# A change to a kernel

A Trainium2 kernel in raw Bass. Each change is traced through the code before it is run; then its result is given, and at the end why.

## The inputs

From the reference program:

~~~python
kernel_name = 'mk_decoder_preln_d1_seqx_r4_7cb0f6'
~~~

The reference program's inputs, by name, type and shape:

~~~text
x: float32 [2, 1024, 256]
ctx_768: float32 [2, 77, 192]
L0_attn_Wq: float32 [256, 256]
L0_attn_bq: float32 [256]
L0_attn_Wk: float32 [256, 256]
L0_attn_bk: float32 [256]
L0_attn_Wv: float32 [256, 256]
L0_attn_bv: float32 [256]
L0_attn_Wo: float32 [256, 256]
L0_attn_bo: float32 [256]
L0_attn_Wrf: float32 [1, 16, 16, 64]
L0_xattn_Wq: float32 [256, 256]
L0_xattn_bq: float32 [256]
L0_xattn_Wk: float32 [192, 256]
L0_xattn_bk: float32 [256]
L0_xattn_Wv: float32 [192, 256]
L0_xattn_bv: float32 [256]
L0_xattn_Wo: float32 [256, 256]
L0_xattn_bo: float32 [256]
L0_ffn_w_q: float32 [256, 512]
L0_ffn_w_k: float32 [256, 512]
L0_ffn_w_gate: float32 [256, 64]
L0_ffn_value_experts: float32 [8, 8, 256, 64]
L0_ffn_output_experts: float32 [8, 8, 64, 256]
~~~

## The kernel

This version passes the check below. Parts that the changes do not touch are left out, as marked.

~~~python
import concourse.bass as bass
from concourse import mybir
from contextlib import ExitStack
def decoder_layer(nc: bass.Bass, d, out: bass.AP):
    fp32 = mybir.dt.float32
    fp32r = mybir.dt.float32r
    bf16 = mybir.dt.bfloat16
    u32 = mybir.dt.uint32
    ALU = mybir.AluOpType
    ACT = mybir.ActivationFunctionType
    AX = mybir.AxisListType
    ACROSS_MAX = bass.bass_isa.ReduceOp.max
    P = 128
    B, S, D = d["x"].shape
    TT = S // P
    CH = 512
    NC = S // CH
    TC = CH // P
    DA = D // P
    HALF = P // 2
    H1, HD1, NF = 16, 16, 64
    V1W = HD1 + 1
    PAIRS1 = H1 // 2
    WIN = 3 * 2 * V1W
    EPS_LN = 1e-5
    H2, HD2 = 8, 32
    DCP, SKV = d["ctxT"].shape[0], d["ctxT"].shape[2] // B
    V2W = HD2 + 1
    K2 = H2 * SKV
    K2C = -(-K2 // P)
    K2L = K2 - (K2C - 1) * P
    FIRST2 = [c * P // SKV for c in range(K2C)]
    HEADS2 = [(min((c + 1) * P, K2) - 1) // SKV + 1 - FIRST2[c] for c in range(K2C)]
    WIDE2 = max(HEADS2) * V2W
    SCALE2 = float(HD2) ** -0.5
    H3, HD3, E3 = 8, 64, 8
    PAIRS3 = H3 // 2
    SCALE3 = float(HD3) ** -0.5
    HK = H3 * HD3
    G = H3 * E3
    BLOCKS = [(c, j) for c in range(NC) for j in range(TC * (c + 1))]
    NB = len(BLOCKS)
    NEP = E3 * PAIRS3
    RING = 4
    LAG = 2
    SLOTS = 2
    AHEAD = 3
    ctx = ExitStack()
    with ctx:
        def sb(name, shape, dt=fp32):
            return ctx.enter_context(nc.sbuf_tensor(name, shape, dt))
        X = sb("X", [P, B, TT, D])
        WkT, WqT, WvT, WoT = (sb(n, [P, DA, D]) for n in ("WkT", "WqT", "WvT", "WoT"))
        W0 = sb("W0", [P, DA, H1 // DA * NF])
        W2q, W2o = sb("W2q", [P, DA, D]), sb("W2o", [P, DA, D])
        Wg = sb("Wg", [P, DA, 96])
# ... lines 57 to 69 left out
        neg = sb("neg", [P, 2, P], bf16)
        kblk = sb("kblk", [P, B, DA, 4 * SKV])
        vblk = sb("vblk", [P, B, K2C, WIDE2])
        xT = sb("xT", [P, DA, S])
# ... lines 74 to 78 left out
        rstd = sb("rstd", [P, 2, 1])
        top = sb("top", [P, 2, H1])
        rc = sb("rc", [P, 2, H1])
        N1_at = lambda k: min(max(0, k - 1), PAIRS1 - 3) * 2 * V1W
        REGION = 15960
        region = sb("region", [P, REGION])
        at = [0]
        def view(words):
            v = region[:, at[0]:at[0] + words]
            at[0] += words
            assert at[0] <= REGION, at
            return v
        W2k = view(2 * D)[0:DCP].rearrange("p (i n) -> p i n", i=2)
        W2v = view(2 * D)[0:DCP].rearrange("p (i n) -> p i n", i=2)
        ctxT = view(2 * B * SKV)[0:DCP].rearrange("p (i n) -> p i n", i=2)
        v2 = expert[0:SKV, 0:B * H2 * V2W].rearrange("p (b h w) -> p b h w", b=B, h=H2)
        bv2 = view(D)
        neg_f = view(2 * P).rearrange("p (i s) -> p i s", i=2)
        at[0] = 0
        E1 = view(TT * H1 * NF).rearrange("p (t n) -> p t n", t=TT)
        kqT = view(DA * S).rearrange("p (a s) -> p a s", a=DA)
        phi_all = view(2 * H1 * NF)
        phi = phi_all.rearrange("p (i n) -> p i n", i=2)
        kk = phi_all.rearrange("p (a s) -> p a s", a=DA)
        V1_all = view((TT - 1) * H1 * V1W + (PAIRS1 - 1) * 2 * V1W + WIN)
        V1 = V1_all[:, 0:TT * H1 * V1W].rearrange("p (t h w) -> p t h w", t=TT, h=H1)
        mk_all = view(TT * H1)
        mk = mk_all.rearrange("p (t h) -> p t h", t=TT)
        ak_all = view(TT * H1)
        ak = ak_all.rearrange("p (t h) -> p t h", t=TT)
        ak_top = view(H1)
        k_max = view(H1)
        N1w = view(PAIRS1 * WIN).rearrange("p (k w) -> p k w", k=PAIRS1)
        at[0] = 5 * 1024
        cx = view(2 * D).rearrange("p (i n) -> p i n", i=2)
        cxT = view(2 * DA * P).rearrange("p (i a s) -> p i a s", i=2, a=DA)
        phT = view(2 * H1 * NF).rearrange("p (i n) -> p i n", i=2)
        at[0] = 0
        V3 = view(TT * PAIRS3 * 3 * HD3).rearrange("p (t a k) -> p t a k", t=TT, a=PAIRS3)
# ... lines 118 to 121 left out
        PT = view(RING * CH).rearrange("p (n s) -> p n s", n=RING)
        after = at[0]
        at[0] = shared
        g3, gw, one = (view(TT * G).rearrange("p (t h e) -> p t h e", t=TT, h=H3) for _ in range(3))
        gidx = view(TT * H3).rearrange("p (t h) -> p t h", t=TT)
        at[0] = after
        raw = view(2 * S).rearrange("p (i s) -> p i s", i=2)
        MO = 4
        mo = raw.rearrange("p i (k s) -> p (i k) s", s=CH)
        mo_hi, mo_lo = (v.rearrange("p a (k s) -> p (a k) s", s=CH) for v in (wide_hi[:, :, :], wide_lo[:, :, :]))
        hot = view(TT * G).rearrange("p (t h e) -> p t h e", t=TT, h=H3)
        gtop = view(TT * H3).rearrange("p (t h) -> p t h", t=TT)
        mx = view(2 * NB).rearrange("p (i n) -> p i n", i=2)
        rden = view(S)
        kst, kx, qq, qx = ([sb(f"{n}{i}", [P, S], fp32r) for i in range(2)]
                           for n in ("kst", "kx", "qq", "qx"))
        picks = lambda e: (kst[0], kst[1], qq[0], qq[1])[e // 2][:, e % 2 * HK:(e % 2 + 1) * HK]
        gT = sb("gT", [P, S], fp32r)
        ps = ctx.enter_context(nc.psum_tensor("ps", [P, 8, CH], fp32))
        PER = dict(
            var_ready=3 * TT, rstd_ready=3 * TT, xn_ready=3 * TT, xnT_ps=3 * TT, xT_ready=3 * TT, bias_added=2 * TT,
            k_ps=2 * NC, k_sb=2 * NC, q_ps=2 * NC, q_sb=2 * NC, v_ps=TT, v_sb=TT, kk_sb=1, kk_ps=1,
            fk_ps=TT, fk_sub=TT, e_ready=TT, ak_top_ready=1, k_max_ready=1, ak_ready=1, w_ready=1, wv_ready=1,
            n_ps=2, n_blk=2 * PAIRS1, za_ps=1, n_ready=3,
            f_ps=2 * TT, f_sub=2 * TT, f_exp=2 * TT, fT_ps=2 * TT, fT_sb=2 * TT,
            num_ps=2 * TT, cx_ready=2 * TT, cxT_ps=2 * TT, cxT_sb=2 * TT, y_ps=2 * TT,
            q2_ps=2 * NC, q2_sb=2 * NC,
            gate_ps=NC, gate_exp=NC, g_ready=NC, gT_ps=1, gT_a=1, gT_v=1,
            val_ps=TT * E3, val_a=TT, val_v=TT * (E3 - 1), v3_ready=TT + 1, picks_ready=E3,
            qk_ps=PAIRS3 * 2 * NC, qk_sb=PAIRS3 * 2 * NC,
            qq_ready=2 * H3, kst_ready=2 * H3, qx_ready=H3, kx_ready=H3, o_sb=2 * H3 * NC,
            s_ps=H3 * NB, s_max=H3 * NB, tile_max=H3, mxT_ps=H3, m_row=H3,
            st_ps=H3 * NB, pt_ready=H3 * NB, av_used=H3 * NB, oT_ready=PAIRS3 * NC - 1 + TC,
            mask_ps=NC * NEP, mo_ready=NC * NEP, mo_hi_ready=NC * NEP, mo_lo_ready=NC * NEP,
            x_lo=TT, windows_clear=1, piece_hi=2 * E3, piece_lo=2 * E3, mo_used=NC * NEP, out_ready=TC,
        )
        sem = {n: ctx.enter_context(nc.semaphore(n)) for n in PER}
        (const_in, cols_in, rows_in, kv_in, x_first, x_second, x_next, front_in, later_in, w3_in, expert_in,
         v2_placed, stored, cleared, blocks_clear, casts, w3_hi, w3_lo, c2k_ps, c2v_ps, c2k_sb, c2v_sb, dve_step) = (
            ctx.enter_context(nc.semaphore(n)) for n in (
                "const_in", "cols_in", "rows_in", "kv_in", "x_first", "x_second", "x_next", "front_in", "later_in",
                "w3_in", "expert_in", "v2_placed", "stored", "cleared", "blocks_clear", "casts", "w3_hi", "w3_lo",
                "c2k_ps", "c2v_ps", "c2k_sb", "c2v_sb", "dve_step"))
        block = ctx.enter_context(nc.Block())
        def until(eng, name, b, k):
            if b * PER[name] + k > 0:
                eng.wait_ge(sem[name], b * PER[name] + k)
        SETUP = 7
        LOADS_KV, LOADS_FRONT, LOADS_LATER = 5, 4, 4
        N1_RUNS = [(0, 1, 0), (1, PAIRS1 - 1, 2 * V1W), (PAIRS1 - 1, PAIRS1, 4 * V1W)]
        PIECES = 2 * E3
        V2_RUNS = [(h, max(h * SKV, c * P), min((h + 1) * SKV, (c + 1) * P), c)
                   for c in range(K2C) for h in range(FIRST2[c], FIRST2[c] + HEADS2[c])]
        NEXT_PIECE_AT = {(q - E3 - 1) * PAIRS3 * NC + 2: q for q in range(E3 + SLOTS, PIECES)}
        QUERIES_AT = {3: (0,), 4: (1,), 7: (2, 3)}
        OFFSET = (0, 10)
        VALUES_AT = OFFSET[1] + TT + 1
        LAST = VALUES_AT + TT
        GATES_AT, GATE_BANK = (VALUES_AT + 2, VALUES_AT + 5), (6, 5)
        SCORES = [(t, c) for t in range(TT) for c in range(t // TC + 1)]
        SCORES_AT = {3: (0, 1, 2), 4: (3, 4), 5: (5, 6), 6: (7, 8), 7: (9, 10), 8: (11,)}
        MAX_ROW_AT, MASKS_AT = 9, 9
        PROJECT_AT = (3, 5, 7, 10)
        SUM_BANK = (3, 7)
        MAX_BANKS = 3
        max_bank = lambda h, m: ((4, 5, 7) if h == 0 else (0, 1, 2))[m % MAX_BANKS]
        PROJECT_FIRST, SCORES_FIRST = 4 * TT, 5 * TT + 4
        ENDS = [sum(TC * (k + 1) for k in range(c + 1)) for c in range(NC)]
        def row_bank(b, a, t):
            return 7 if a else 3 if b else 2 + t % 2
        def due(s, lag):
            return [(a, s - OFFSET[a] - lag) for a in range(2) if 0 <= s - OFFSET[a] - lag < TT]
        def piece_used(eng, b, q):
            if q < E3:
                until(eng, "val_ps", b, (q + 1) * TT)
            else:
                until(eng, "mo_used", b, (q - E3 + 1) * PAIRS3 * NC)
        @block.sync
        def _(sp):
# ... lines 201 to 208 left out
            sp.dma_start(cols[:, :], d["cols"]).then_inc(cols_in, 16)
            for w, n in ((WkT, "WkT"), (WqT, "WqT"), (WvT, "WvT"), (W0, "W0")):
                sp.dma_start(w[:, :, :], d[n]).then_inc(front_in, 16)
            for w, n in ((WoT, "WoT"), (W2q, "W2q"), (W2o, "W2o"), (Wg, "Wg")):
# ... lines 213 to 216 left out
            for bb in range(B):
                for h, r0, r1, c in V2_RUNS:
                    w0 = (h - FIRST2[c]) * V2W
                    sp.dma_start(vblk[r0 - c * P:r1 - c * P, bb, c, w0:w0 + V2W],
                                 v2[r0 - h * SKV:r1 - h * SKV, bb, h, :]).then_inc(v2_placed, 16)
            sp.wait_ge(v2_placed, 16 * B * len(V2_RUNS))
            sp.dma_start(expert[:, :], d["W3q"]).then_inc(w3_in, 16)
# ... lines 224 to 238 left out
        def _(pool):
            cleared_so_far = [0]
            def clear(what, value):
                pool.memset(what, value).then_inc(cleared, 1)
                cleared_so_far[0] += 1
                pool.wait_ge(cleared, cleared_so_far[0])
            clear(minus_half[:, :], -0.5)
            def piece_low(b, q):
                g = b * PIECES + q
                until(pool, "piece_hi", b, q + 1)
                pool.tensor_tensor(expert_lo[:, g % SLOTS, :], expert[:, :],
                                   expert_hi[:, g % SLOTS, :].bitcast(fp32), ALU.subtract
                                   ).then_inc(sem["piece_lo"], 1)
                until(pool, "piece_lo", b, q + 1)
            def queries_low(b, h):
                i, own = h % 2, HALF * (h % 2)
                until(pool, "qq_ready", b, 2 * h + 1)
                if h >= 2:
                    until(pool, "st_ps", b, (h - 1) * NB)
                pool.tensor_tensor(qx[i][own:own + HALF, :], raw[own:own + HALF, 0, :],
                                   qq[i][own:own + HALF, :].bitcast(fp32), ALU.subtract
                                   ).then_inc(sem["qx_ready"], 1)
                until(pool, "qx_ready", b, h + 1)
            for b in range(B):
                def rstd_of(b, a, t):
                    until(pool, "var_ready", b, a * TT + t + 1)
                    pool.tensor_tensor(rstd[:, t % 2, :], ve[:, t % 2, :], minus_half[:, :],
                                       ALU.pow).then_inc(sem["rstd_ready"], 1)
                    until(pool, "rstd_ready", b, a * TT + t + 1)
                def add_bias(b, a, t):
                    until(pool, "xn_ready", b, a * TT + t + 1)
                    if b + a + t == 0:
                        pool.wait_ge(rows_in, 16)
                    pool.tensor_tensor(X[:, b, t, :], X[:, b, t, :], rows[:, 1 + a, :],
                                       ALU.add).then_inc(sem["bias_added"], 1)
                    until(pool, "bias_added", b, a * TT + t + 1)
                def norm_step(b, a, s):
                    if s < TT:
                        rstd_of(b, a, s)
                    if s and a < 2:
                        add_bias(b, a, s - 1)
# ... lines 280 to 299 left out
                until(pool, "ak_top_ready", b, 1)
                pool.partition_all_reduce(k_max, ak_top, P, ACROSS_MAX).then_inc(sem["k_max_ready"], 1)
                for q in range(SLOTS):
                    piece_low(b, q)
# ... lines 304 to 312 left out
                for t in range(TT):
                    until(pool, "val_v", b, TT * (E3 - 2) + t + 1)
                    pool.tensor_tensor(V3_heads[:, t], V3_heads[:, t],
                                       gtop[:, t, :].rearrange("p (a i) -> p a i", i=2).unsqueeze(3)
                                       .broadcast_to([P, PAIRS3, 2, HD3]), ALU.mult).then_inc(sem["v3_ready"], 1)
                    until(pool, "v3_ready", b, t + 2)
                piece_low(b, E3 + 1)
                for h in range(1, H3):
                    queries_low(b, h)
                for e in range(E3):
                    until(pool, "st_ps", b, (H3 - 1 + e // 2 % 2) * NB)
                    until(pool, "picks_ready", b, e)
                    pool.tensor_copy(picks(e).rearrange("p (h k) -> p h k", h=H3),
                                     pick_f.rearrange("p (h e) -> p h e", h=H3)[:, :, e:e + 1]
                                     .broadcast_to([P, H3, HD3])).then_inc(sem["picks_ready"], 1)
                until(pool, "picks_ready", b, E3)
                for m in range(NC * NEP):
# ... lines 330 to 334 left out
        def _(act):
            def copy(dst, src, name):
                act.activation(dst, src, ACT.Copy).then_inc(sem[name], 1)
            def norm_evac(b, a, t):
                until(act, "xnT_ps", b, a * TT + t + 1)
                if a == 2:
                    act.activation(wide_hi[:, :, t * P:(t + 1) * P],
                                   ps[:, 7, 0:D].rearrange("p (a s) -> p a s", a=DA), ACT.Copy)
                copy(xT[:, :, t * P:(t + 1) * P],
                     ps[:, row_bank(b, a, t), 0:D].rearrange("p (a s) -> p a s", a=DA), "xT_ready")
            def biased(dst, n, bank, col, ready, name, b):
                c, half = n // 2, n % 2
                until(act, ready, b, n + 1)
                act.activation(dst[:, half, c * CH:(c + 1) * CH], ps[:, bank + n % 2, :], ACT.Identity,
                               bias=cols[:, col + half:col + half + 1]).then_inc(sem[name], 1)
            def piece_high(b, q):
                g = b * PIECES + q
                act.wait_ge(expert_in, 16 * (g + 1))
                if g >= SLOTS:
                    piece_used(act, (g - SLOTS) // PIECES, (g - SLOTS) % PIECES)
                copy(expert_hi[:, g % SLOTS, :], expert[:, :], "piece_hi")
# ... lines 356 to 368 left out
            for b in range(B):
                for n in range(2 * NC):
                    biased(kqT, n, 2, 2, "k_ps", "k_sb", b)
                until(act, "k_sb", b, 2 * NC)
                act.activation(kk, kqT, ACT.Square).then_inc(sem["kk_sb"], 1)
                for t in range(TT):
                    for n in QUERIES_AT.get(t, ()):
                        biased(kqT, n, 7 - n % 2, 0, "q_ps", "q_sb", b)
                    until(act, "fk_sub", b, t + 1)
                    act.activation(E1[:, t, :], E1[:, t, :], ACT.Exp).then_inc(sem["e_ready"], 1)
                    if b == 0 and t in (1, 4):
                        i = t // 4
# ... lines 381 to 383 left out
                def gates(c):
                    until(act, "gate_ps", b, c + 1)
                    act.activation(g3[:, c * TC:(c + 1) * TC].rearrange("p t h e -> p (t h e)"),
                                   ps[:, GATE_BANK[c], 0:TC * G], ACT.Exp, scale=-1.0).then_inc(sem["gate_exp"], 1)
                until(act, "ak_ready", b, 1)
                act.activation(ak_all, ak_all, ACT.Exp).then_inc(sem["w_ready"], 1)
                for s in range(LAST):
                    if s in (2, 3):
# ... lines 392 to 404 left out
                    for a, t in due(s, 0):
                        wide, scale = (H1 * NF, 1.0) if a == 0 else (K2, SCALE2)
                        until(act, "f_sub", b, a * TT + t + 1)
                        act.activation(phi[:, t % 2, 0:wide], phi[:, t % 2, 0:wide], ACT.Exp,
                                       scale=scale).then_inc(sem["f_exp"], 1)
                    for a, t in due(s, 3):
                        until(act, "cxT_ps", b, a * TT + t + 1)
# ... lines 412 to 426 left out
                def qk_evac(p, n):
                    i, c = n // NC, n % NC
                    until(act, "qk_ps", b, p * 2 * NC + n + 1)
                    if p and n == 0:
                        until(act, "kst_ready", b, 4 * p)
                        until(act, "qx_ready", b, 2 * p)
                        until(act, "kx_ready", b, 2 * p)
                        until(act, "qq_ready", b, 4 * p)
                    act.activation(raw[:, i, c * CH:(c + 1) * CH], ps[:, 6, :], ACT.Copy,
                                   scale=(SCALE3, 1.0)[i]).then_inc(sem["qk_sb"], 1)
                def split(h, k):
                    i, own, oth = h % 2, HALF * (h % 2), HALF * (1 - h % 2)
                    if k == 0:
                        until(act, "qk_sb", b, (h // 2 + 1) * 2 * NC)
                        if h >= 2:
                            until(act, "st_ps", b, (h - 1) * NB)
                        copy(qq[i][own:own + HALF, :], raw[own:own + HALF, 0, :], "qq_ready")
                    elif k == 1:
                        copy(qq[i][oth:oth + HALF, :], raw[own:own + HALF, 0, :], "qq_ready")
                    else:
                        copy(kx[i][own:own + HALF, :], raw[own:own + HALF, 1, :], "kx_ready")
                def masked_high(m):
                    until(act, "mo_ready", b, m + 1)
                    if m >= MO:
                        until(act, "mo_used", b, m - MO + 1)
                    copy(mo_hi[:, m % MO, :], mo[:, m % MO, :], "mo_hi_ready")
                def evacuate(h, c):
                    own, oth, cs = HALF * (h % 2), HALF * (1 - h % 2), slice(c * CH, (c + 1) * CH)
                    until(act, "av_used", b, h * NB + ENDS[c])
                    if h % 2 == 0 and h:
                        until(act, "oT_ready", b, (h // 2 - 1) * NC + c + 1)
                    copy(oT[own:own + HALF, h // 2, cs], ps[own:own + HALF, SUM_BANK[c], :], "o_sb")
                    copy(rden[own:own + HALF, cs], ps[oth:oth + HALF, SUM_BANK[c], :], "o_sb")
# ... lines 460 to 466 left out
                for h in range(H3):
                    for n, (c, j) in enumerate(BLOCKS):
# ... lines 469 to 471 left out
                        if g >= RING:
                            until(act, "av_used", b, g - RING + 1)
                        act.activation(PT[:, g % RING, lo:CH], ps[:, 4 + g % 2, 0:CH - lo], ACT.Exp
                                       ).then_inc(sem["pt_ready"], 1)
                        if h + 1 < H3 and n < 3:
# ... lines 477 to 494 left out
        def _(dve):
            steps = [0]
            def step(ins):
                steps[0] += 1
                ins.then_inc(dve_step, 1)
                dve.wait_ge(dve_step, steps[0])
            def norm_stats(b, a, t):
                i = t % 2
                step(dve.bn_stats(st[:, i, :], X[:, b, t, :]))
                step(dve.bn_aggr(mv[:, i, :], st[:, i, :]))
                dve.tensor_scalar(ve[:, i, :], mv[:, i, 1:2], EPS_LN, None, ALU.add).then_inc(sem["var_ready"], 1)
            def norm_apply(b, a, t):
                i, idx = t % 2, a * TT + t
                x = X[:, b, t, :]
                until(dve, "rstd_ready", b, idx + 1)
                if idx >= 2:
                    until(dve, "xnT_ps", b, idx - 1)
                dve.tensor_scalar(xn[:, i, :], x, mv[:, i, 0:1], rstd[:, i, 0:1],
                                  ALU.subtract, ALU.mult).then_inc(sem["xn_ready"], 1)
            dve.memset(kblk[:, :, :, :], 0.0).then_inc(blocks_clear, 1)
            dve.memset(vblk[:, :, :, :], 0.0).then_inc(blocks_clear, 1)
            dve.wait_ge(x_first, 16)
            for t in range(TT):
                if t == TC:
                    dve.wait_ge(x_second, 16)
                norm_stats(0, 0, t)
                if t:
                    norm_apply(0, 0, t - 1)
            norm_apply(0, 0, TT - 1)
            dve.wait_ge(const_in, 16)
            dve.wait_ge(kv_in, 16 * LOADS_KV)
            dve.tensor_copy(ident_b[:, :], ident).then_inc(casts, 1)
            dve.tensor_copy(neg[:, :, :], neg_f).then_inc(casts, 1)
            step(dve.memset(v2[:, :, :, HD2:V2W], 1.0))
            for bb in range(B):
                dve.wait_ge(c2v_ps, bb + 1)
                dve.tensor_tensor(v2[:, bb, :, 0:HD2],
                                  ps[0:SKV, 6 + bb, 0:D].rearrange("p (h k) -> p h k", h=H2),
                                  bv2[0:SKV].rearrange("p (h k) -> p h k", h=H2),
                                  ALU.add).then_inc(c2v_sb, 1)
            for b in range(B):
                step(dve.memset(V1_all, 1.0))
                for t in range(TT):
                    f = ps[:, 2 - 2 * (t % 2):4 - 2 * (t % 2), :].rearrange("p a (h f) -> p (a h) f", f=NF)
                    until(dve, "fk_ps", b, t + 1)
                    step(dve.tensor_reduce(mk[:, t, :], f, AX.X, ALU.max))
                    dve.tensor_tensor(E1[:, t, :].rearrange("p (h f) -> p h f", f=NF), f,
                                      mk[:, t, :].unsqueeze(2).broadcast_to([P, H1, NF]),
                                      ALU.subtract).then_inc(sem["fk_sub"], 1)
                    until(dve, "v_ps", b, t + 1)
                    dve.tensor_tensor(V1[:, t, :, 0:HD1],
                                      ps[:, 4 + t % 2, 0:D].rearrange("p (h k) -> p h k", h=H1),
                                      rows[:, 0, :].rearrange("p (h k) -> p h k", h=H1),
                                      ALU.add).then_inc(sem["v_sb"], 1)
                until(dve, "kk_ps", b, 1)
                step(dve.scalar_tensor_tensor(ak_all, ps[:, 6, 0:TT * H1], -0.5, mk_all, ALU.mult, ALU.add))
                dve.tensor_reduce(ak_top, ak.rearrange("p t h -> p h t"), AX.X, ALU.max
                                  ).then_inc(sem["ak_top_ready"], 1)
                def gates(c):
                    ts = slice(c * TC, (c + 1) * TC)
                    g3f = g3[:, ts].rearrange("p t h e -> p (t h e)")
                    g3h, gwh, oneh, hoth = (v[:, ts].rearrange("p t h e -> p (t h) e") for v in (g3, gw, one, hot))
                    gt, gi = gtop[:, ts].rearrange("p t h -> p (t h)"), gidx[:, ts].rearrange("p t h -> p (t h)")
                    each = lambda v: v.unsqueeze(2).broadcast_to([P, TC * H3, E3])
                    until(dve, "gate_exp", b, c + 1)
                    step(dve.tensor_scalar(g3f, g3f, 1.0, None, ALU.add))
                    step(dve.reciprocal(g3f, g3f))
                    step(dve.tensor_reduce(gt, g3h, AX.X, ALU.max))
                    step(dve.tensor_tensor(oneh, g3h, each(gt), ALU.is_equal))
                    step(dve.scalar_tensor_tensor(gwh, oneh, -float(E3),
                                                  iota_e.unsqueeze(1).broadcast_to([P, TC * H3, E3]),
                                                  ALU.mult, ALU.add))
                    step(dve.tensor_reduce(gi, gwh, AX.X, ALU.min))
                    step(dve.tensor_tensor(hoth, gwh, each(gi), ALU.is_equal))
                    dve.tensor_tensor(gwh, hoth, each(gt), ALU.mult).then_inc(sem["g_ready"], 1)
                until(dve, "k_max_ready", b, 1)
                dve.tensor_tensor(ak, ak, k_max.unsqueeze(1).broadcast_to([P, TT, H1]),
                                  ALU.subtract).then_inc(sem["ak_ready"], 1)
                until(dve, "w_ready", b, 1)
                dve.tensor_tensor(V1.rearrange("p t h w -> p (t h) w"), V1.rearrange("p t h w -> p (t h) w"),
                                  ak_all.unsqueeze(2).broadcast_to([P, TT * H1, V1W]),
                                  ALU.mult).then_inc(sem["wv_ready"], 1)
                for s in range(LAST):
                    if s - 2 in GATES_AT:
                        gates(GATES_AT.index(s - 2))
                    if s == 2:
                        until(dve, "za_ps", b, 1)
                        for k0, k1, w0 in N1_RUNS:
                            dens = N1w[:, k0:k1, w0 + HD1:w0 + 2 * V1W:V1W]
                            dve.tensor_tensor(dens, dens, ps[:, 6, 2 * k0:2 * k1].rearrange("p (a i) -> p a i", i=2),
                                              ALU.add).then_inc(sem["n_ready"], 1)
                    for a, t in due(s, 0):
                        i = t % 2
                        H = (H1, H2)[a]
                        until(dve, "f_ps", b, a * TT + t + 1)
                        if a == 0:
                            f = ps[:, 2:4, :].rearrange("p a (h f) -> p (a h) f", f=NF)
                            o = phi[:, i, :].rearrange("p (h f) -> p h f", f=NF)
                            m, mb = top[:, i, 0:H], top[:, i, 0:H].unsqueeze(2).broadcast_to([P, H, NF])
                        else:
                            f = ps[:, 2:4, 0:4 * SKV].rearrange("p a (h f) -> p a h f", f=SKV)
                            o = phi[:, i, 0:K2].rearrange("p (a h f) -> p a h f", a=DA, f=SKV)
                            m = top[:, i, 0:H].rearrange("p (a h) -> p a h", a=DA)
                            mb = m.unsqueeze(3).broadcast_to([P, DA, 4, SKV])
                        step(dve.tensor_reduce(m, f, AX.X, ALU.max))
                        if t >= 2:
                            until(dve, "fT_ps", b, a * TT + t - 1)
                        dve.tensor_tensor(o, f, mb, ALU.subtract).then_inc(sem["f_sub"], 1)
                    if s == 1:
                        until(dve, "n_ps", b, 2)
                        until(dve, "windows_clear", b, 1)
                        for k in range(PAIRS1):
                            w0 = k * 2 * V1W - N1_at(k)
                            n1 = ps[:, 4 + k // 4, k % 4 * P:k % 4 * P + 2 * V1W]
                            dve.tensor_copy(N1w[0:HALF, k, w0:w0 + V1W], n1[0:HALF, 0:V1W]
                                            ).then_inc(sem["n_blk"], 1)
                            dve.tensor_copy(N1w[HALF:P, k, w0 + V1W:w0 + 2 * V1W], n1[HALF:P, V1W:2 * V1W]
                                            ).then_inc(sem["n_blk"], 1)
                    for a, t in due(s, 2):
                        i = t % 2
                        H, HD, W = (H1, HD1, V1W) if a == 0 else (H2, HD2, V2W)
                        num = ps[:, 6, 0:H * W].rearrange("p (h w) -> p h w", w=W)
                        until(dve, "num_ps", b, a * TT + t + 1)
                        step(dve.reciprocal(rc[:, i, 0:H], num[:, :, HD]))
                        if t >= 2:
                            until(dve, "cxT_ps", b, a * TT + t - 1)
                        dve.tensor_tensor(cx[:, i, :].rearrange("p (h k) -> p h k", h=H), num[:, :, 0:HD],
                                          rc[:, i, 0:H].unsqueeze(2).broadcast_to([P, H, HD]),
                                          ALU.mult).then_inc(sem["cx_ready"], 1)
                    for a, t in due(s, 5):
                        norm_apply(b, a + 1, t)
                    for a, t in due(s, 7):
                        if a:
                            cs = slice(t * P, (t + 1) * P)
                            until(dve, "xT_ready", b, 2 * TT + t + 1)
                            dve.tensor_tensor(wide_lo[:, :, cs], xT[:, :, cs], wide_hi[:, :, cs].bitcast(fp32),
                                              ALU.subtract).then_inc(sem["x_lo"], 1)
                    for a, t in due(s, 4):
                        until(dve, "y_ps", b, a * TT + t + 1)
                        until(dve, "bias_added", b, a * TT + t + 1)
                        step(dve.tensor_tensor(X[:, b, t, :], ps[:, 5, 0:D], X[:, b, t, :], ALU.add))
                        norm_stats(b, a + 1, t)
                until(dve, "gT_a", b, 1)
                dve.tensor_tensor(gT[G:2 * G, :].rearrange("p (i s) -> p i s", i=NC), ps[0:G, 4:4 + NC, :],
                                  gT[0:G, :].bitcast(fp32).rearrange("p (i s) -> p i s", i=NC),
                                  ALU.subtract).then_inc(sem["gT_v"], 1)
                def split(h):
                    i, own, oth = h % 2, HALF * (h % 2), HALF * (1 - h % 2)
                    until(dve, "qk_sb", b, (h // 2 + 1) * 2 * NC)
                    if h >= 2:
                        until(dve, "st_ps", b, (h - 1) * NB)
                    dve.tensor_copy(kst[i][own:own + HALF, :], raw[own:own + HALF, 1, :]
                                    ).then_inc(sem["kst_ready"], 1)
                    until(dve, "kst_ready", b, 2 * h + 1)
                    dve.tensor_tensor(kst[i][oth:oth + HALF, :], raw[own:own + HALF, 1, :],
                                      kst[i][own:own + HALF, :].bitcast(fp32), ALU.subtract
                                      ).then_inc(sem["kst_ready"], 1)
                def maximum(h, m):
                    i, (t, c) = h % 2, SCORES[m]
                    if h >= 2 and m == 0:
                        until(dve, "mxT_ps", b, h - 1)
                    w, at_mx = min(CH, (t + 1) * P - c * CH), t + c * (TT - TC)
                    until(dve, "s_ps", b, h * NB + m + 1)
                    dve.tensor_reduce(mx[:, i, at_mx:at_mx + 1], ps[:, max_bank(h, m), 0:w], AX.X, ALU.max
                                      ).then_inc(sem["s_max"], 1)
                    if m == NB - 1:
                        until(dve, "s_max", b, (h + 1) * NB)
                        dve.tensor_tensor(mx[:, i, TC:TT], mx[:, i, TC:TT], mx[:, i, TT:NB], ALU.max
                                          ).then_inc(sem["tile_max"], 1)
                def max_row(h):
                    i, oth = h % 2, HALF * (1 - h % 2)
                    until(dve, "mxT_ps", b, h + 1)
                    if b == 0 and h < 2:
                        dve.wait_ge(cleared, SETUP)
                    dve.scalar_tensor_tensor(qx[i][oth:oth + TT, :].rearrange("p (t s) -> p t s", t=TT),
                                             ps[0:TT, 6, 0:P].unsqueeze(1).broadcast_to([TT, TT, P]), -1.0,
                                             ident[0:TT, 0:TT].unsqueeze(2).broadcast_to([TT, TT, P]),
                                             ALU.mult, ALU.mult).then_inc(sem["m_row"], 1)
                def normalise(p, c, k=0, parts=1):
                    cs = slice(c * CH + k * CH // parts, c * CH + (k + 1) * CH // parts)
                    until(dve, "o_sb", b, 2 * (NC * (2 * p + 1) + c + 1))
                    step(dve.reciprocal(rden[:, cs], rden[:, cs]))
                    dve.tensor_tensor(oT[:, p, cs], oT[:, p, cs], rden[:, cs], ALU.mult
                                      ).then_inc(sem["oT_ready"], 1)
# ... lines 679 to 701 left out
                def masked(m):
                    p, c = m // NC % PAIRS3, m % NC
                    until(dve, "mask_ps", b, m + 1)
                    if m >= MO:
                        until(dve, "mo_lo_ready", b, m - MO + 1)
                    dve.tensor_tensor(mo[:, m % MO, :], ps[:, m % AHEAD, :], oT[:, p, c * CH:(c + 1) * CH],
                                      ALU.mult).then_inc(sem["mo_ready"], 1)
# ... lines 709 to 714 left out
                for m in range(NC * NEP):
# ... lines 716 to 720 left out
                    dve.tensor_tensor(mo_lo[:, m % MO, :], mo[:, m % MO, :], mo_hi[:, m % MO, :].bitcast(fp32),
                                      ALU.subtract).then_inc(sem["mo_lo_ready"], 1)
                    if 1 <= m <= TC:
                        normalise(PAIRS3 - 1, NC - 1, m - 1, TC)
# ... lines 725 to 739 left out
        def _(pe):
            mm = pe.matmul
            def norm_transpose(b, a, t):
                idx = a * TT + t
                until(pe, "xn_ready", b, idx + 1)
                until(pe, "xT_ready", b, idx if b + a else idx - 1)
                for h in range(DA):
                    last = pe.transpose(ps[:, row_bank(b, a, t), h * P:(h + 1) * P],
                                        xn[:, t % 2, h * P:(h + 1) * P], ident)
                last.then_inc(sem["xnT_ps"], 1)
            def values(b, n):
# ... lines 751 to 758 left out
                elif n >= 4 + TT:
                    until(pe, "val_v", b, n - 3 - TT)
                rows_of, columns = slice(t * P, (t + 1) * P), lambda w, i: w[:, g % SLOTS, i * HK:(i + 1) * HK]
                parts = [(x, w, i) for i in range(DA)
                         for x, w in ((wide_hi, expert_hi), (wide_hi, expert_lo), (wide_lo, expert_hi))]
                for k, (x, w, i) in enumerate(parts):
                    last = mm(ps[:, n % 4, :], x[:, i, rows_of], columns(w, i),
                              start=(k == 0), stop=(k == len(parts) - 1))
                last.then_inc(sem["val_ps"], 1)
            def projection(n, bank, w, name):
                c, half = n // 2, n % 2
                for i in range(DA):
                    last = mm(ps[:, bank + n % 2, :], w[:, i, half * P:(half + 1) * P],
                              xT[:, i, c * CH:(c + 1) * CH], start=(i == 0), stop=(i == DA - 1))
                last.then_inc(sem[name], 1)
            def cross_keys_values():
                pe.wait_ge(kv_in, 16 * LOADS_KV)
                for a in range(DA):
                    for i in range(2):
                        last = mm(ps[:, a, 0:B * SKV], W2k[:, i, a * P:(a + 1) * P], ctxT[:, i, :],
                                  start=(i == 0), stop=(i == 1))
                last.then_inc(c2k_ps, 1)
                for bb in range(B):
                    for i in range(2):
                        last = mm(ps[0:SKV, 6 + bb, 0:D], ctxT[:, i, bb * SKV:(bb + 1) * SKV], W2v[:, i, :],
                                  start=(i == 0), stop=(i == 1))
                    last.then_inc(c2v_ps, 1)
# ... lines 786 to 790 left out
            for b in range(B):
                until(pe, "xT_ready", b, TT)
                for n in range(2 * NC):
                    if n >= 2:
                        until(pe, "k_sb", b, n - 1)
                    projection(n, 2, WkT, "k_ps")
                until(pe, "k_sb", b, 2 * NC)
                pe.wait_ge(c2k_sb, B)
                pe.wait_ge(c2v_sb, B)
                if b:
                    until(pe, "out_ready", b - 1, TC)
                for t in range(TT):
                    if t == 1:
                        until(pe, "kk_sb", b, 1)
                        for m in range(TT * DA):
                            last = mm(ps[:, 6, m * 8:m * 8 + 96], kk[:, m % DA, m // DA * P:(m // DA + 1) * P],
                                      head_of, start=(m == 0), stop=(m == TT * DA - 1), skip_group_check=True)
                        last.then_inc(sem["kk_ps"], 1)
                    if t >= 2:
                        until(pe, "fk_sub", b, t - 1)
                    for a in range(DA):
                        last = mm(ps[:, 2 - 2 * (t % 2) + a, :], kqT[:, a, t * P:(t + 1) * P], W0[:, a, :],
                                  start=True, stop=True)
                    last.then_inc(sem["fk_ps"], 1)
                    if t >= 2:
                        until(pe, "v_sb", b, t - 1)
                    for i in range(DA):
                        last = mm(ps[:, 4 + t % 2, 0:D], xT[:, i, t * P:(t + 1) * P], WvT[:, i, :],
                                  start=(i == 0), stop=(i == DA - 1))
                    last.then_inc(sem["v_ps"], 1)
                    for n in QUERIES_AT.get(t, ()):
                        until(pe, "q_sb", b, n)
                        projection(n, 7 - n % 2, WqT, "q_ps")
                until(pe, "fk_sub", b, TT - 1)
                if b == 0:
                    pe.wait_ge(later_in, 16 * LOADS_LATER)
                def gates(c):
                    until(pe, "xT_ready", b, 2 * TT + (c + 1) * TC)
                    until(pe, "cx_ready", b, 2 * TT)
                    if c:
                        until(pe, "var_ready", b, 3 * TT)
                    for t in range(TC):
                        for i in range(DA):
                            last = mm(ps[:, GATE_BANK[c], t * G:t * G + 96],
                                      xT[:, i, (c * TC + t) * P:(c * TC + t + 1) * P], Wg[:, i, :],
                                      start=(t + i == 0), stop=(t == TC - 1 and i == DA - 1), skip_group_check=True)
                    last.then_inc(sem["gate_ps"], 1)
                for s in range(LAST):
                    for a, t in due(s, 0):
                        if a == 0:
                            until(pe, "q_sb", b, 2 * (t // TC + 1))
                        else:
                            until(pe, "q2_sb", b, 2 * (t // TC + 1) if s <= TT + 5 else 2 * NC)
                            if t == 0:
                                pe.wait_ge(v2_placed, 16 * B * len(V2_RUNS))
                        until(pe, "f_sub", b, a * TT + t)
                        for i in range(DA):
                            if a == 0:
                                last = mm(ps[:, 2 + i, :], kqT[:, i, t * P:(t + 1) * P], W0[:, i, :],
                                          start=True, stop=True)
                            else:
                                last = mm(ps[:, 2 + i, 0:4 * SKV], kqT[:, i, t * P:(t + 1) * P],
                                          kblk[:, b, i, :], start=True, stop=True)
                        last.then_inc(sem["f_ps"], 1)
                    if s == 2:
                        until(pe, "n_blk", b, 2 * PAIRS1)
                        for k0, k1, w0 in N1_RUNS:
                            last = mm(ps[:, 6, 2 * k0:2 * k1], eps_blk,
                                      N1w[:, k0:k1, w0 + HD1:w0 + 2 * V1W:V1W], start=True, stop=True)
                        last.then_inc(sem["za_ps"], 1)
                    for a, t in due(s, 1):
                        until(pe, "f_exp", b, a * TT + t + 1)
                        until(pe, "fk_sub", b, TT)
                        until(pe, "fT_sb", b, a * TT + t)
                        for k in range((PAIRS1, K2C)[a]):
                            r = P if a == 0 else min(P, K2 - k * P)
                            last = pe.transpose(ps[0:r, k // TC, k % TC * P:(k % TC + 1) * P],
                                                phi[:, t % 2, k * P:k * P + r], ident)
                        last.then_inc(sem["fT_ps"], 1)
                    if s < 2:
                        until(pe, "e_ready", b, TT)
                        until(pe, "wv_ready", b, 1)
                        for p in range(s * PAIRS1 // 2, (s + 1) * PAIRS1 // 2):
                            for t in range(TT):
                                c0 = (t * PAIRS1 + p) * 2 * V1W
                                last = mm(ps[:, 4 + p // 4, p % 4 * P:p % 4 * P + WIN], E1[:, t, p * P:(p + 1) * P],
                                          V1_all[:, c0:c0 + WIN], start=(t == 0), stop=(t == TT - 1))
                        last.then_inc(sem["n_ps"], 1)
                    for a, t in due(s, 2):
                        until(pe, "fT_sb", b, a * TT + t + 1)
                        until(pe, "cx_ready", b, a * TT + t)
                        if a + t == 0:
                            until(pe, "n_ready", b, len(N1_RUNS))
                        chunks = (PAIRS1, K2C)[a]
                        for k in range(chunks):
                            if a == 0:
                                w0, w, r, src = N1_at(k), WIN, P, N1w[:, k, :]
                            else:
                                w0, w, r = FIRST2[k] * V2W, HEADS2[k] * V2W, min(P, K2 - k * P)
                                src = vblk[0:r, b, k, 0:w]
                            last = mm(ps[:, 6, w0:w0 + w], phT[0:r, t % 2, k * P:(k + 1) * P], src,
                                      start=(k == 0), stop=(k == chunks - 1), skip_group_check=True)
                        last.then_inc(sem["num_ps"], 1)
                    for a, t in due(s, 3):
# ... lines 895 to 899 left out
                    for a, t in due(s, 4):
# ... lines 901 to 903 left out
                        for i in range(DA):
                            last = mm(ps[:, 5, 0:D], cxT[:, t % 2, i, :], (WoT, W2o)[a][:, i, :],
                                      start=(i == 0), stop=(i == DA - 1))
                        last.then_inc(sem["y_ps"], 1)
                    for a, t in due(s, 6):
                        norm_transpose(b, a + 1, t)
                        if a == 0 and t % TC == TC - 1:
                            until(pe, "xT_ready", b, TT + t + 1)
                            until(pe, "f_sub", b, TT + max(0, s - OFFSET[1] + 1))
                            for n in range(2 * (t // TC), 2 * (t // TC) + 2):
                                if n >= 2:
# ... lines 915 to 924 left out
                def project(p, n):
                    which, c = n // NC, n % NC
                    until(pe, "qk_sb", b, p * 2 * NC + n)
                    if n in (0, 2 * NC - 1) and p:
                        until(pe, "m_row", b, 2 * p - 1 + (n > 0))
                    parts = [(w, x, i) for i in range(DA)
                             for w, x in ((W3_hi, wide_hi), (W3_lo, wide_hi), (W3_hi, wide_lo))]
                    for k, (w, x, i) in enumerate(parts):
                        last = mm(ps[:, 6, :], w[:, which, i, p * P:(p + 1) * P], x[:, i, c * CH:(c + 1) * CH],
                                  start=(k == 0), stop=(k == len(parts) - 1))
                    last.then_inc(sem["qk_ps"], 1)
# ... lines 936 to 951 left out
                def max_rows(h):
                    until(pe, "tile_max", b, h + 1)
                    until(pe, "qk_sb", b, min((h + 1) // 2 + 1, PAIRS3) * 2 * NC - (h % 2 and h + 1 < H3))
                    pe.transpose(ps[0:TT, 6, 0:P], mx[:, h % 2, 0:TT], ident).then_inc(sem["mxT_ps"], 1)
# ... lines 956 to 986 left out
                def mask(m):
                    n, c = m // NC, m % NC
                    e, p = n // PAIRS3, n % PAIRS3
                    until(pe, "mo_ready", b, m - AHEAD + 1)
                    until(pe, "picks_ready", b, e + 1)
                    mm(ps[:, m % AHEAD, :], picks(e)[:, p * P:(p + 1) * P], gT[:, c * CH:(c + 1) * CH],
                       start=True, stop=True).then_inc(sem["mask_ps"], 1)
                for h in range(H3):
                    i = h % 2
# ... lines 996 to 1046 left out
def kernel(x, ctx_768, L0_attn_Wq, L0_attn_bq, L0_attn_Wk, L0_attn_bk, L0_attn_Wv, L0_attn_bv, L0_attn_Wo,
# ... lines 1048 to 1053 left out
    P = 128
    arr = lambda a: np.asarray(a)
    def halves(w):
        w = arr(w)
        return w.reshape(w.shape[0] // P, P, -1).transpose(1, 0, 2)
    x, c = arr(x), arr(ctx_768)
    B, S, D = x.shape
    DC = c.shape[2]
    f = x.dtype
    wrf = arr(L0_attn_Wrf)[0]
    H1, HD1, NF = wrf.shape
# ... lines 1065 to 1068 left out
    E, H, _, K = ve.shape
# ... lines 1070 to 1074 left out
    TT = S // P
    const = np.concatenate([
        np.eye(P), np.where(r // NF == k // NF, 1e-6, 0.0),
        (r // HD1 == np.arange(96)[None, :]), (r % (H * E) == np.arange(H * E)[None, :]),
        np.tile(np.arange(E)[None, :], (P, 1))], axis=1).astype(f)
# ... lines 1080 to 1100 left out
    for name, a in data.items():
        a = np.ascontiguousarray(a)
        arrays[f"in_{name}"] = a
        d[name] = nc.dram_tensor(f"in_{name}", a.shape, mybir.dt.from_np(a.dtype), kind="ExternalInput").ap()
    out = nc.dram_tensor("out_0", (B, S, D), mybir.dt.from_np(x.dtype), kind="ExternalOutput").ap()
# ... lines 1106 to 1109 left out
~~~

## The check

Each version is built for the chip and then run in the instruction-level simulator with its race detector on. The run must end, and the outputs must be finite and agree with the reference within bounds. A version can fail by a data race, a semaphore race, a deadlock, NaN or inf, wrong values, a read of memory that it has not written, or a refusal by the build. The simulator fills memory that was never written with NaN and refuses most reads of bytes that still belong to an earlier tile.

## Change 1, to the kernel above

~~~diff
--- before.py
+++ after.py
@@ -141,9 +141,9 @@
         PER = dict(
             var_ready=3 * TT, rstd_ready=3 * TT, xn_ready=3 * TT, xnT_ps=3 * TT, xT_ready=3 * TT, bias_added=2 * TT,
             k_ps=2 * NC, k_sb=2 * NC, q_ps=2 * NC, q_sb=2 * NC, v_ps=TT, v_sb=TT, kk_sb=1, kk_ps=1,
-            fk_ps=TT, fk_sub=TT, e_ready=TT, ak_top_ready=1, k_max_ready=1, ak_ready=1, w_ready=1, wv_ready=1,
+            fk_ps=TT, mk_ready=DA * TT, fk_sub=TT, e_ready=TT, ak_top_ready=1, k_max_ready=1, ak_ready=1, w_ready=1, wv_ready=1,
             n_ps=2, n_blk=2 * PAIRS1, za_ps=1, n_ready=3,
-            f_ps=2 * TT, f_sub=2 * TT, f_exp=2 * TT, fT_ps=2 * TT, fT_sb=2 * TT,
+            f_ps=2 * TT, top_ready=2 * TT * DA, f_sub=2 * TT, f_exp=2 * TT, fT_ps=2 * TT, fT_sb=2 * TT,
             num_ps=2 * TT, cx_ready=2 * TT, cxT_ps=2 * TT, cxT_sb=2 * TT, y_ps=2 * TT,
             q2_ps=2 * NC, q2_sb=2 * NC,
             gate_ps=NC, gate_exp=NC, g_ready=NC, gT_ps=1, gT_a=1, gT_v=1,
@@ -535,12 +535,18 @@
             for b in range(B):
                 step(dve.memset(V1_all, 1.0))
                 for t in range(TT):
-                    f = ps[:, 2 - 2 * (t % 2):4 - 2 * (t % 2), :].rearrange("p a (h f) -> p (a h) f", f=NF)
+                    f = ps[:, 2 - 2 * (t % 2):4 - 2 * (t % 2), :].rearrange("p g (a h f) -> p a g h f", a=DA, f=NF)
+                    m4 = mk[:, t, :].rearrange("p (a g h) -> p a g h", a=DA, g=2)
+                    e4 = E1[:, t, :].rearrange("p (a g h f) -> p a g h f", a=DA, g=2, f=NF)
                     until(dve, "fk_ps", b, t + 1)
-                    step(dve.tensor_reduce(mk[:, t, :], f, AX.X, ALU.max))
-                    dve.tensor_tensor(E1[:, t, :].rearrange("p (h f) -> p h f", f=NF), f,
-                                      mk[:, t, :].unsqueeze(2).broadcast_to([P, H1, NF]),
-                                      ALU.subtract).then_inc(sem["fk_sub"], 1)
+                    for a in range(DA):
+                        dve.tensor_reduce(m4[:, a], f[:, a], AX.X, ALU.max).then_inc(sem["mk_ready"], 1)
+                    for a in range(DA):
+                        until(dve, "mk_ready", b, t * DA + a + 1)
+                        last = dve.tensor_tensor(e4[:, a], f[:, a],
+                                                 m4[:, a].unsqueeze(3).broadcast_to([P, 2, H1 // 4, NF]),
+                                                 ALU.subtract)
+                    last.then_inc(sem["fk_sub"], 1)
                     until(dve, "v_ps", b, t + 1)
                     dve.tensor_tensor(V1[:, t, :, 0:HD1],
                                       ps[:, 4 + t % 2, 0:D].rearrange("p (h k) -> p h k", h=H1),
@@ -587,19 +593,20 @@
                         i = t % 2
                         H = (H1, H2)[a]
                         until(dve, "f_ps", b, a * TT + t + 1)
-                        if a == 0:
-                            f = ps[:, 2:4, :].rearrange("p a (h f) -> p (a h) f", f=NF)
-                            o = phi[:, i, :].rearrange("p (h f) -> p h f", f=NF)
-                            m, mb = top[:, i, 0:H], top[:, i, 0:H].unsqueeze(2).broadcast_to([P, H, NF])
-                        else:
-                            f = ps[:, 2:4, 0:4 * SKV].rearrange("p a (h f) -> p a h f", f=SKV)
-                            o = phi[:, i, 0:K2].rearrange("p (a h f) -> p a h f", a=DA, f=SKV)
-                            m = top[:, i, 0:H].rearrange("p (a h) -> p a h", a=DA)
-                            mb = m.unsqueeze(3).broadcast_to([P, DA, 4, SKV])
-                        step(dve.tensor_reduce(m, f, AX.X, ALU.max))
+                        F = (NF, SKV)[a]
+                        f = ps[:, 2:4, 0:H * F // 2].rearrange("p g (a h f) -> p a g h f", a=DA, f=F)
+                        o = phi[:, i, 0:H * F].rearrange("p (a g h f) -> p a g h f", a=DA, g=2, f=F)
+                        m = top[:, i, 0:H].rearrange("p (a g h) -> p a g h", a=DA, g=2)
+                        for q in range(DA):
+                            dve.tensor_reduce(m[:, q], f[:, q], AX.X, ALU.max).then_inc(sem["top_ready"], 1)
                         if t >= 2:
                             until(dve, "fT_ps", b, a * TT + t - 1)
-                        dve.tensor_tensor(o, f, mb, ALU.subtract).then_inc(sem["f_sub"], 1)
+                        for q in range(DA):
+                            until(dve, "top_ready", b, (a * TT + t) * DA + q + 1)
+                            last = dve.tensor_tensor(o[:, q], f[:, q],
+                                                     m[:, q].unsqueeze(3).broadcast_to([P, 2, H // 4, F]),
+                                                     ALU.subtract)
+                        last.then_inc(sem["f_sub"], 1)
                     if s == 1:
                         until(dve, "n_ps", b, 2)
                         until(dve, "windows_clear", b, 1)
@@ -809,8 +816,11 @@
                     if t >= 2:
                         until(pe, "fk_sub", b, t - 1)
                     for a in range(DA):
-                        last = mm(ps[:, 2 - 2 * (t % 2) + a, :], kqT[:, a, t * P:(t + 1) * P], W0[:, a, :],
-                                  start=True, stop=True)
+                        for g in range(2):
+                            r, wide = slice(g * HALF, (g + 1) * HALF), CH // 2
+                            last = mm(ps[:, 2 - 2 * (t % 2) + g, a * wide:(a + 1) * wide],
+                                      kqT[r, a, t * P:(t + 1) * P], W0[r, a, g * wide:(g + 1) * wide],
+                                      start=True, stop=True)
                     last.then_inc(sem["fk_ps"], 1)
                     if t >= 2:
                         until(pe, "v_sb", b, t - 1)
@@ -844,13 +854,13 @@
                             if t == 0:
                                 pe.wait_ge(v2_placed, 16 * B * len(V2_RUNS))
                         until(pe, "f_sub", b, a * TT + t)
+                        wide = (P * DA, 2 * SKV)[a]
                         for i in range(DA):
-                            if a == 0:
-                                last = mm(ps[:, 2 + i, :], kqT[:, i, t * P:(t + 1) * P], W0[:, i, :],
+                            for g in range(2):
+                                r, cols_of = slice(g * HALF, (g + 1) * HALF), slice(g * wide, (g + 1) * wide)
+                                last = mm(ps[:, 2 + g, i * wide:(i + 1) * wide], kqT[r, i, t * P:(t + 1) * P],
+                                          W0[r, i, cols_of] if a == 0 else kblk[r, b, i, cols_of],
                                           start=True, stop=True)
-                            else:
-                                last = mm(ps[:, 2 + i, 0:4 * SKV], kqT[:, i, t * P:(t + 1) * P],
-                                          kblk[:, b, i, :], start=True, stop=True)
                         last.then_inc(sem["f_ps"], 1)
                     if s == 2:
                         until(pe, "n_blk", b, 2 * PAIRS1)
~~~

### Trace

1. Diff in order.
- `PER` gains `mk_ready=DA * TT` and `top_ready=2 * TT * DA`: two more semaphores.
- DVE key pass: views of PSUM banks 2,3 or 0,1 and of `E1` become (a, g, h, f), and that of `mk` (a, g, h). One reduce and one subtract become two each. `step` gives way to `mk_ready`, and `fk_sub` comes from the second subtract.
- DVE query pass: the same on banks 2,3, `top`, `phi`, with `top_ready` and `f_sub`, for self (a=0) and cross (a=1).
- PE key pass: two K=128 matmuls become four K=64 ones, with g choosing the partition half and the bank, and a choosing the column half.
- PE query pass: the same in banks 2,3 with `W0` or `kblk`.

2. Sizes. `SCORES` must match `NB`, and its scheduled indices 0..11 give 12 entries. With TC=4 and NC=2 this is 4·1+4·2=12, so TT=8 and S=1024. DA=2 follows from `W0` with `H1 // DA * NF` filling one 512-column bank, and from D=H1·HD1=256. Per batch, `mk_ready` counts 16 and `top_ready` 32. `PER` plus the named list is around a hundred semaphores, and the Trainium skill's overview gives 256 per core. Space closes.

3. Does dropping half the contraction lose terms in the key pass? Old: `kqT[:, a, ...]` against all of `W0[:, a, :]`. Each half a holds 128 features, eight heads of 16, and 512 columns, eight heads of 64. The old output was read as `(a h) f` with a per-head max, so the columns run head by head, and a per-head product requires every other head's rows to be zero. Rows 0-63 are heads 0-3, needing columns 0-255, and rows 64-127 are heads 4-7, needing columns 256-511. The new slice is `W0[r, a, g * wide:(g + 1) * wide]` with wide=256, which matches. The filling of `W0` is left out, but the per-head use fixes its block form.

4. Is the output permuted in the same way on both sides? PE writes bank base+g, columns a·256. DVE reads `p g (a h f) -> p a g h f` with a=2, f=64, so h=4. Trip a=1, g=0: PE writes base bank, columns 256-511, heads 8-11. DVE puts their maxima at `(a g h)` = 8+0+h and `E1` at column (8+h)·64. The last, a=1, g=1, gives heads 12-15. This agrees with the head-major order used by `V1` and by `E1[:, t, p * P:(p + 1) * P]`.

5. Cross queries. `kblk` has 4·SKV columns per half and heads of 32 features. Rows 0-63 are heads 0,1, needing columns 0..2·SKV, and `wide = (P * DA, 2 * SKV)[a]` gives 2·SKV. For a=0 it gives 256. PE writes columns i·wide, and DVE slices `0:H * F // 2` = 4·SKV and splits it into a=2, h=2, f=SKV. For a=0 the width is 16·64/2=512. `phi` at `0:H * F` equals the old `0:K2`, since 8·SKV=K2. Unwritten `kblk` regions are cleared by `dve.memset(kblk...)`, and the old code read the same bytes. The writer of the key blocks is left out; the old per-head max with 4 heads per half fixes its column order.

6. Do two row tiles write one bank at once? The Trainium skill's PSUM page says different row tiles must not write one bank at the same time. Sequence at t=0: (a0,g0) bank 2, (a0,g1) bank 3, (a1,g0) bank 2, (a1,g1) bank 3. At t=1 the banks are 0,1,0,1. Rows 0-63 always go to the even bank and rows 64-127 to the odd one. Query steps use `2 + g`, with the same property. Before them bank 2/3 was used by K projections with all 128 rows, drained by `until(pe, "k_sb", b, 2 * NC)`. In batch 0, bank 0/1 came from the cross keys, drained by `c2k_sb`. The f transposes into 0/1 come after `fk_sub` = TT. Separate row tiles get separate banks throughout.

7. Does the second `start=True` in a bank damage the first result? It clears bits, not data, and each matmul is a complete group with `stop=True`, so nothing in the bank is still accumulating. Columns 0-255 keep their values.

8. One increment for four matmuls: `last.then_inc(sem["fk_ps"], 1)` sits on (a1,g1), which runs in a different row group from (a1,g0). Can the latter land later? The tensor engine page states that matmuls complete in program order even when tiled, and that an increment on the last is sound. Closed.

9. Operand legality. Both matmul inputs start at partition 0 or 64 with 64 rows, and the output has 128 partitions from 0. Both inputs share the half `r`. Widths of 256 and 2·SKV stay inside one bank, since 4·SKV fit before. DVE operands after indexing a or q are [P,2,H//4,F], three free dims, as the old cross form had. `m4[:, a].unsqueeze(3)` is [P,2,4,1], broadcast to [P,2,4,NF]. Only one tensor input is in PSUM.

10. DVE read after write. Key trip t=0: reduces bring `mk_ready` to 1 and 2. Subtract a=0 waits for 1, subtract a=1 for 2. Middle, t=4: waits 9, 10. Last, t=7: 15, 16, equal to the `PER` total, so b=1 begins with 17. Could another increment satisfy wait 1? Both come from DVE, strict FIFO, in order. Queries: t=0,a=0 waits 1,2, and the last, a=1,t=7, waits (15)·2+2=32. Steps interleave a=0 from s and a=1 from s-10; TT=8 finishes a=0 at s=7, before a=1 starts at s=10, so the order of increments is monotone.

11. What did `step` carry away? It waited for the reduce; its write is now waited for through both thresholds. Later `ak_all` reads `mk_all` after the 16th `mk_ready` wait. The `top` slot i is rewritten at t+2, after `f_ps` for t+2, which PE issued only past `until(pe, "f_sub", b, a * TT + t)`, hence after the readers. `dve_step` remains a local count matched to its own increments.

12. The first subtract has no increment. ACT's Exp waits for `fk_sub` t+1 or `f_sub`, set by the second subtract. VectorE is strict FIFO and the next op does not start until the pipe empties, so the second's completion follows the first's. PE's overwrite of the banks, after `fk_sub` t-1, also follows both reads. For `phi`, the wait on `fT_ps` still precedes both subtracts.

13. Deadlock? From t=2, PE for t needs `fk_sub` t-1, and DVE needs `fk_ps` t+1, as before. The new waits are met by instructions issued ahead of them on the same queue.

14. Name clashes: `g`, `r`, `wide`, `cols_of` on PE are assigned before use. The transpose loop sets its own `r`, and the context loop sets `r` in both branches. On DVE, `q`, `F`, `last` replace no printed closure name, and no printed line uses `mb` afterwards.

15. Weighing. No fault found in the values, order or legality. The riskiest access is the pair of row-tile matmuls running together into PSUM; `ps[:, 2 + g, ...]` closes it by giving each row half its own bank, with in-order matmul completion behind the single increment. The forecast is a pass, with residual doubt over the left-out layouts of `W0` and `kblk`.

Verdict before the run: it passes the check (chance of passing: 88 in 100).

### Result

The version passed the check. It also gave the right result on a Trainium2 chip.

## Why change 1 passed

A near version failed with a data race:

~~~text
PsumBankConflict: PSUM bank conflict (core 0): PE WRITE(ps) and the earlier DVE READ(ps) both use PSUM bank 0, partitions 0-31, and nothing orders them: the earlier instruction is DVE instruction #44 and engine PE is only synchronized with DVE instructions through #39.
Prior Instruction I-2634 : DVE TensorTensor wait:S[mk_ready]>=2 out=[dt.float32@region_set+512:[[15960, 128], [1, 512]]] in=[dt.float32@ps_set+128:[[4096, 128], [512, 4], [1, 128]], dt.float32@region_set+14540:[[15960, 128], [1, 8], [0, 64]]] op=AluOpType.subtract  update:S[fk_sub]++1
[cut]
~~~

From that version to this one (the hunks that bear on the fault; 2 others are left out):

~~~diff
--- before.py
+++ after.py
@@ -538,8 +536,7 @@
                 step(dve.memset(V1_all, 1.0))
                 for t in range(TT):
-                    f = ps[:, 0:QUADS, t % 2 * DA * P:(t % 2 + 1) * DA * P].rearrange(
-                        "p g (a i f) -> p a g i f", a=DA, f=NF)
-                    m4 = mk[:, t, :].rearrange("p (a g i) -> p a g i", a=DA, g=QUADS)
-                    e4 = E1[:, t, :].rearrange("p (a g i f) -> p a g i f", a=DA, g=QUADS, f=NF)
+                    f = ps[:, 2 - 2 * (t % 2):4 - 2 * (t % 2), :].rearrange("p g (a h f) -> p a g h f", a=DA, f=NF)
+                    m4 = mk[:, t, :].rearrange("p (a g h) -> p a g h", a=DA, g=2)
+                    e4 = E1[:, t, :].rearrange("p (a g h f) -> p a g h f", a=DA, g=2, f=NF)
                     until(dve, "fk_ps", b, t + 1)
                     for a in range(DA):
@@ -820,8 +817,9 @@
                         until(pe, "fk_sub", b, t - 1)
                     for a in range(DA):
-                        for g in range(QUADS):
-                            r, c0 = slice(g * QUAD, (g + 1) * QUAD), t % 2 * DA * P + a * P
-                            last = mm(ps[:, g, c0:c0 + P], kqT[r, a, t * P:(t + 1) * P],
-                                      W0[r, a, g * P:(g + 1) * P], start=True, stop=True)
+                        for g in range(2):
+                            r, wide = slice(g * HALF, (g + 1) * HALF), CH // 2
+                            last = mm(ps[:, 2 - 2 * (t % 2) + g, a * wide:(a + 1) * wide],
+                                      kqT[r, a, t * P:(t + 1) * P], W0[r, a, g * wide:(g + 1) * wide],
+                                      start=True, stop=True)
                     last.then_inc(sem["fk_ps"], 1)
                     if t >= 2:
~~~

The easiest place to break is PE writing step t+1 while DVE still reads step t. PE has no `fk_sub` wait at t=1, and from t=2 it waits only `until(pe, "fk_sub", b, t - 1)`, which covers reads through step t-2. Bank choice must cover the rest.

`ps[:, 2 - 2 * (t % 2) + g, ...]` does: t=0 uses banks 2,3, t=1 uses 0,1, and t=2 returns to 2,3 after `fk_sub` reaches 1, so after both subtracts of t=0. Within a step, g gives each 64-row tile its own bank, as the PSUM page's rule on different row tiles asks.

The near version used banks 0 to 3 at every t and alternated only columns, `t % 2 * DA * P`. The message names the DVE subtract waiting for `mk_ready` 2 and reading `ps+128` over four banks: that is t=0, a=1. PE's write to bank 0 is not ordered behind it; the PE instruction is not named, but it is likely t=1's first-bank matmul. The columns differ, yet the message and the skill page both decide by bank and quadrant. The new DVE view and the new PE target restore the alternating pair. The query pass keeps banks 2,3 at each step, ordered by `until(pe, "f_sub", b, a * TT + t)`.

The trace in hindsight. The forecast was right. Steps 6 and 12 decided it: the bank pairs 2,3 and 0,1, and the overwrite behind `fk_sub`. Neither joined them for t=1, where no `fk_sub` wait exists and the alternation alone protects. Step 12 is false in "the next op does not start until the pipe empties": the VectorE page says an op that is not held starts earlier. Steps 3 and 5 inferred the left-out layouts of `W0` and `kblk`; the right result settles that their used blocks match. The remaining counts hold on recount: 100 semaphores, 12 scores, `mk_ready` 16 and `top_ready` 32 per batch.

To carry over. When a matmul is split over row tiles and its PSUM target is re-laid out, list the banks written at t against those the reader of t-1 still holds, and confirm that a wait or a different bank separates them; different columns of one bank do not.
